# A change to a kernel

A Trainium2 kernel in Tile. Each change is traced through the code before it is run; then its result is given, and at the end why.

## The kernel

This version passes the check below. Parts that the changes do not touch are left out, as marked.

~~~python
from contextlib import ExitStack
import concourse.bass as bass
import concourse.tile as tile
from concourse import mybir
from concourse.masks import make_identity
from concourse._compat import with_exitstack
F32 = mybir.dt.float32
BF = mybir.dt.bfloat16
I32 = mybir.dt.int32
AF = mybir.ActivationFunctionType
ALU = mybir.AluOpType
AX = mybir.AxisListType
PSUM = bass.MemoryType.PSUM
DRAM = bass.MemoryType.DRAM
EPS = 1e-5
def split_edges(n_edges):
    for p in range(128, 0, -1):
        if n_edges % p == 0:
            return p, n_edges // p
@with_exitstack
def general_path(
    ctx: ExitStack,
# ... lines 23 to 34 left out
):
    nc = tc.nc
    P = 128
    N, D = x.shape
    E, A = edge_attr.shape
    L, R = weights.shape[:2]
    NT = (N + P - 1) // P
    NP = NT * P
    K = R * NP
    HI = K // P
    NLAST = N - (NT - 1) * P
    EP, ET = split_edges(E)
    S = P - 1
    T = 4 * ((E // S + 1 + 3) // 4)
    ROWS = T * S + 1
    A1 = A + 1
    W = A + 3
    PAD = float(K + 1)
    DC = D // P
    NB = (R + 1) * DC
    const = ctx.enter_context(tc.tile_pool(name="const", bufs=1))
    dram = ctx.enter_context(tc.tile_pool(name="dram", bufs=1, space=DRAM))
    table = dram.tile([ROWS, W], F32, name="table")
    attr_t = dram.tile([A1, T * P], F32, name="attr_t")
    sums = dram.tile([K, D], F32, name="sums")
    x_mid = [dram.tile([N, D], F32, name=f"x_mid{l}") for l in range(L - 1)]
    def unordered(ins, group, reason):
        tc.declare_no_dep(ins.ins, group=group, reason=reason)
        tc.add_to_no_dep_group(group, ins.ins)
    def after_all(ins, earlier):
        for e in earlier:
            tc.add_manual_dep(ins.ins, e.ins.name, mybir.DependencyInfo(
                mybir.DependencyClass.Sync, mybir.DependencyReason.DATA))
    ident = const.tile([P, P], F32, name="ident")
    make_identity(nc, ident)
    ident_b = const.tile([P, P], BF, name="ident_b")
    nc.vector.tensor_copy(ident_b, ident)
    iota_f = const.tile([P, P], F32, name="iota_f")
    nc.gpsimd.iota(iota_f, pattern=[[1, P]], base=0, channel_multiplier=0,
                   allow_small_or_imprecise_dtypes=True)
    rel = const.tile([P, P], F32, name="rel")
    nc.gpsimd.iota(rel, pattern=[[1, P]], base=0, channel_multiplier=-1,
                   allow_small_or_imprecise_dtypes=True)
    row_f = const.tile([P, 1], F32, name="row_f")
    nc.gpsimd.iota(row_f, pattern=[[1, 1]], base=0, channel_multiplier=1,
                   allow_small_or_imprecise_dtypes=True)
    before = const.tile([P, P], F32, name="before")
    nc.vector.tensor_scalar(before, rel, 0.0, None, op0=ALU.is_gt)
    after = const.tile([P, P], F32, name="after")
    nc.vector.tensor_scalar(after, rel, 0.0, None, op0=ALU.is_lt)
    shift = const.tile([P, P], F32, name="shift")
    nc.vector.tensor_scalar(shift, rel, 1.0, None, op0=ALU.is_equal)
    ones = const.tile([P, P], F32, name="ones")
    nc.vector.memset(ones, 1.0)
    b_sb = const.tile([1, L, D], F32, name="b_sb")
    nc.scalar.dma_start(b_sb, biases[None, :, :])
    ew_sb = const.tile([A1, D], F32, name="ew_sb")
    nc.scalar.dma_start(ew_sb[:A, :], edge_w)
    nc.scalar.dma_start(ew_sb[A:A1, :], edge_b[None, :])
    x0 = const.tile([P, NT, D], F32, name="x0")
# ... lines 95 to 99 left out
    inv = const.tile([P, HI], F32, name="inv")
    src_i = const.tile([P, T], I32, name="src_i")
    seg = const.tile([P, T], F32, name="seg")
    row_i = const.tile([P, T], I32, name="row_i")
    GA = 8
    with tc.tile_pool(name="keys", bufs=1) as keys, tc.tile_pool(name="hot", bufs=3) as hot, \
            tc.tile_pool(name="hist", bufs=1, space=PSUM) as hist_p:
        zero = keys.tile([P, 2048], F32, name="zero")
# ... lines 108 to 114 left out
        pad = keys.tile([P, W], F32, name="pad")
# ... lines 116 to 121 left out
        dst_i = keys.tile([EP, ET], I32, name="dst_i")
        nc.sync.dma_start(dst_i, dst.rearrange("(p t) -> p t", p=EP))
        typ_i = keys.tile([EP, ET], I32, name="typ_i")
        nc.sync.dma_start(typ_i, edge_type.rearrange("(p t) -> p t", p=EP))
        src_e = keys.tile([EP, ET], I32, name="src_e")
        nc.sync.dma_start(src_e, src.rearrange("(p t) -> p t", p=EP))
        lo_i = keys.tile([EP, ET], I32, name="lo_i")
        nc.vector.tensor_scalar(lo_i, dst_i, P - 1, None, op0=ALU.bitwise_and)
        hi_i = keys.tile([EP, ET], I32, name="hi_i")
        nc.vector.tensor_scalar(hi_i, dst_i, 7, None, op0=ALU.arith_shift_right)
        lo = keys.tile([EP, ET], BF, name="lo")
        nc.vector.tensor_copy(lo, lo_i)
        hi = keys.tile([EP, ET], BF, name="hi")
        nc.vector.scalar_tensor_tensor(hi, typ_i, float(NT), hi_i, op0=ALU.mult, op1=ALU.add)
        meta = keys.tile([EP, ET, 3], F32, name="meta")
        nc.vector.memset(meta[:, :, 0], 1.0)
        key = keys.tile([EP, ET], F32, name="key")
# ... lines 139 to 141 left out
        iota_b = keys.tile([P, HI if HI > P else P], BF, name="iota_b")
        nc.gpsimd.iota(iota_b, pattern=[[1, iota_b.shape[1]]], base=0, channel_multiplier=0,
                       allow_small_or_imprecise_dtypes=True)
        before_b = keys.tile([P, P], BF, name="before_b")
        nc.vector.tensor_copy(before_b, before)
        def one_hots(t0, g):
            oh_lo = hot.tile([EP, GA, P], BF, name="oh_lo")
            nc.vector.tensor_tensor(oh_lo[:, :g], iota_b[:EP, None, :P].to_broadcast([EP, g, P]),
                                    lo[:, t0:t0 + g, None].to_broadcast([EP, g, P]), op=ALU.is_equal)
            oh_hi = hot.tile([EP, GA, HI], BF, name="oh_hi")
            nc.vector.tensor_tensor(oh_hi[:, :g], iota_b[:EP, None, :HI].to_broadcast([EP, g, HI]),
                                    hi[:, t0:t0 + g, None].to_broadcast([EP, g, HI]), op=ALU.is_equal)
            return oh_lo, oh_hi
        count_p = hist_p.tile([P, HI], F32, name="count_p")
# ... lines 156 to 161 left out
        count = keys.tile([P, HI], F32, name="count")
        nc.vector.tensor_copy(count, count_p)
        least1 = keys.tile([P, HI], F32, name="least1")
        nc.vector.tensor_scalar(least1, count, 1.0, None, op0=ALU.max)
        nc.vector.reciprocal(inv, least1)
        run_a = keys.tile([P, HI], F32, name="run_a")
        run_b = keys.tile([P, HI], F32, name="run_b")
# ... lines 169 to 175 left out
        first_p = hist_p.tile([P, HI], F32, name="first_p")
        nc.tensor.matmul(first_p, before, count, start=True, stop=False)
        nc.tensor.matmul(first_p, ones, cur, start=False, stop=True)
        first = keys.tile([P, HI], F32, name="first")
        nc.vector.tensor_copy(first, first_p)
        used_p = hist_p.tile([P, HI], F32, name="used_p")
        nc.tensor.matmul(used_p, ident, first, start=True, stop=False, skip_group_check=True)
        place = keys.tile([EP, ET], F32, name="place")
        puts = []
        place_i = keys.tile([EP, ET], I32, name="place_i")
        with tc.tile_pool(name="rank", bufs=3) as rank, \
                tc.tile_pool(name="rank_p", bufs=2, space=PSUM) as rank_p:
            for t0 in range(0, ET, GA):
                g = min(GA, ET - t0)
                rec = rank.tile([EP, GA, W], F32, name="rec", bufs=4)
# ... lines 191 to 194 left out
                for h0 in range(0, g, 4):
                    h = min(4, g - h0)
                    row_p = rank_p.tile([P, 4, P], F32, name="row_p")
# ... lines 198 to 201 left out
                    lo_t = rank.tile([P, 4, P], F32, name="lo_t")
                    nc.vector.tensor_scalar(lo_t[:, :h, :EP], row_p[:, :h, :EP], row_f, None,
                                            op0=ALU.is_equal)
                    same = rank.tile([EP, 4, P], BF, name="same")
# ... lines 206 to 210 left out
                    for i0 in range(0, h, 2):
                        n = min(2, h - i0)
                        at_p = rank_p.tile([EP, 2, HI], F32, name="at_p")
                        for i in range(i0, i0 + n):
                            used = rank.tile([P, HI], F32, name="used", bufs=4)
# ... lines 216 to 223 left out
                        mine = rank.tile([EP, 2, HI], F32, name="mine")
# ... lines 225 to 235 left out
    with tc.tile_pool(name="prep1", bufs=1) as prep1, tc.tile_pool(name="prep", bufs=3) as prep, \
            tc.tile_pool(name="prep_p", bufs=2, space=PSUM) as prep_p:
        key1 = prep1.tile([P, T], F32, name="key1")
        for t0 in range(0, T, GA):
            g = min(GA, T - t0)
            rec = prep.tile([P, GA, W], F32, name="rec_s")
# ... lines 242 to 246 left out
            turned = prep.tile([A1, GA, P], F32, name="turned")
            for h0 in range(0, g, 4):
                h = min(4, g - h0)
                turn_p = prep_p.tile([A1, 4, P], F32, name="turn_p")
# ... lines 251 to 255 left out
        begins = prep1.tile([P, T, 2], F32, name="begins")
        for c0 in range(0, T, 512):
            c1 = min(T, c0 + 512)
            prev_p = prep_p.tile([P, 512], F32, name="prev_p")
            nc.tensor.matmul(prev_p[:, :c1 - c0], shift, key1[:, c0:c1], start=True, stop=True)
            nc.vector.tensor_tensor(begins[:, c0:c1, 0], key1[:, c0:c1], prev_p[:, :c1 - c0],
                                    op=ALU.not_equal)
            seg_p = prep_p.tile([P, 512], F32, name="prev_p")
            nc.tensor.matmul(seg_p[:, :c1 - c0], after, begins[:, c0:c1, 0], start=True, stop=True)
            nc.vector.tensor_copy(seg[:, c0:c1], seg_p[:, :c1 - c0])
        nc.vector.tensor_mul(begins[:, :, 1], begins[:, :, 0], key1)
        nowhere = prep1.tile([P, 1], F32, name="nowhere")
        nc.vector.tensor_scalar(nowhere, row_f, PAD, None, op0=ALU.add)
        minus = prep1.tile([P, 1], F32, name="minus")
        nc.vector.tensor_scalar(minus, nowhere, 1.0, -1.0, op0=ALU.add, op1=ALU.mult)
        done = prep1.tile([P, 1], F32, name="done")
        nc.vector.tensor_scalar(done, row_f, 0.0, None, op0=ALU.is_gt)
        for c0 in range(0, T, 200):
            c1 = min(T, c0 + 200)
            to_p = prep_p.tile([P, 200, 2], F32, name="to_p")
            for t0 in range(c0, c1, 4):
                h = min(4, c1 - t0)
                oh = prep.tile([P, 4, P], F32, name="oh_seg")
                nc.vector.tensor_tensor(oh[:, :h], iota_f[:, None, :].to_broadcast([P, h, P]),
                                        seg[:, t0:t0 + h, None].to_broadcast([P, h, P]), op=ALU.is_equal)
                for i in range(h):
                    nc.tensor.matmul(to_p[:, t0 + i - c0, :], oh[:, i, :], begins[:, t0 + i, :],
                                     start=True, stop=True)
            to = prep.tile([P, 200, 2], F32, name="to")
            nc.vector.tensor_copy(to[:, :c1 - c0], to_p[:, :c1 - c0])
            row_s = prep.tile([P, 200], F32, name="row_s")
            nc.vector.scalar_tensor_tensor(row_s[:, :c1 - c0], to[:, :c1 - c0, 0], minus,
                                           to[:, :c1 - c0, 1], op0=ALU.mult, op1=ALU.add)
            nc.vector.tensor_scalar(row_i[:, c0:c1], row_s[:, :c1 - c0], done, nowhere,
                                    op0=ALU.mult, op1=ALU.add)
    state = ctx.enter_context(tc.tile_pool(name="state", bufs=1))
    x_sb = state.tile([P, NT, D], F32, name="x_sb")
    edge = ctx.enter_context(tc.tile_pool(name="edge", bufs=3))
    wpool = ctx.enter_context(tc.tile_pool(name="wpool", bufs=1))
    node = ctx.enter_context(tc.tile_pool(name="node", bufs=2))
    eps = const.tile([P, 1], F32, name="eps")
    nc.vector.memset(eps, EPS)
    def edge_phase(l, x_rows, readers):
        with tc.tile_pool(name=f"edge_p{l}", bufs=3, space=PSUM) as edge_p:
            last, puts = None, []
            for t0 in range(0, T, 2):
                if t0 % GA == 0:
                    g = min(GA, T - t0)
                    at = edge.tile([A1, GA, P], F32, name="at", bufs=2)
                    nc.sync.dma_start(at[:, :g, :].rearrange("a g p -> a (g p)"),
                                      attr_t[:, t0 * P:(t0 + g) * P])
                xs = edge.tile([P, 2, D], F32, name="xs", bufs=6)
                ew_p = edge_p.tile([P, 2, D], F32, name="ew_p")
                for i in range(2):
                    t = t0 + i
                    nc.gpsimd.indirect_dma_start(
                        out=xs[:, i, :], out_offset=None, in_=x_rows[:, :],
                        in_offset=bass.IndirectOffsetOnAxis(ap=src_i[:, t:t + 1], axis=0))
                    nc.tensor.matmul(ew_p[:, i, :], at[:, t % GA, :], ew_sb, start=True, stop=True)
                oh = edge.tile([P, 2, P], F32, name="oh")
                nc.vector.tensor_tensor(oh, iota_f[:, None, :].to_broadcast([P, 2, P]),
                                        seg[:, t0:t0 + 2, None].to_broadcast([P, 2, P]), op=ALU.is_equal)
                prod = edge.tile([P, 2, D], F32, name="prod")
                nc.vector.tensor_mul(prod, ew_p, xs)
                msg = edge.tile([P, 2, D], F32, name="msg")
                nc.scalar.activation(msg, prod, AF.Relu)
                sum_p = edge_p.tile([P, 2, D], F32, name="sum_p")
                for i in range(2):
                    if last is None:
                        nc.vector.memset(msg[0:1, 0, :], 0.0)
                    else:
                        nc.vector.tensor_copy(msg[0:1, i, :], last)
                    nc.tensor.matmul(sum_p[:, i, :], oh[:, i, :], msg[:, i, :], start=True, stop=True)
                    last = sum_p[0:1, i, :]
                res = edge.tile([P, 2, D], F32, name="res", bufs=4)
                nc.scalar.activation(res, sum_p, AF.Copy)
                for i in range(2):
                    put = nc.gpsimd.indirect_dma_start(
# ... lines 334 to 338 left out
                    puts.append(put)
        return puts
    def load_weights(l):
        w_sb = wpool.tile([P, NB, D], F32, name="w_sb")
        nc.scalar.dma_start(w_sb[:, :R * DC, :], weights[l].rearrange("r (c p) e -> p (r c) e", p=P))
        nc.scalar.dma_start(w_sb[:, R * DC:, :], roots[l].rearrange("(c p) e -> p c e", p=P))
        return w_sb
    def node_phase(l, w_sb, x_in, x_out, puts):
        loads = []
        rows = sums.rearrange("(r c p) d -> c p r d", r=R, p=P)
        with tc.tile_pool(name=f"node_p{l}", bufs=2, space=PSUM) as node_p:
            for c in range(NT):
                n = P if c < NT - 1 else NLAST
                h = node.tile([P, R, D], F32, name="h", bufs=3)
                loads.append(nc.sync.dma_start(h, rows[c]))
                after_all(loads[-1], puts)
                hs = node.tile([P, R, D], F32, name="hs")
                nc.vector.tensor_mul(hs, h, inv[:, c::NT, None].to_broadcast([P, R, D]))
                t_p = node_p.tile([P, NB, P], F32, name="t_p")
                for k in range(NB):
                    r, d = divmod(k, DC)
                    block = hs[:, r, d * P:(d + 1) * P] if r < R else x_in[:, c, d * P:(d + 1) * P]
                    nc.tensor.transpose(t_p[:, k, :], block, ident)
                t_s = node.tile([P, NB, P], F32, name="t_s")
                nc.scalar.activation(t_s[:, :NB // 2], t_p[:, :NB // 2], AF.Copy)
                nc.vector.tensor_copy(t_s[:, NB // 2:], t_p[:, NB // 2:])
                o_p = node_p.tile([P, D], F32, name="o_p")
                for k in range(NB):
                    nc.tensor.matmul(o_p, t_s[:, k, :], w_sb[:, k, :], start=(k == 0), stop=False)
                nc.tensor.matmul(o_p, ones[0:1, :], b_sb[:, l, :], start=False, stop=True)
                nc.vector.scalar_tensor_tensor(x_sb[:, c, :], o_p, 0.0, x_in[:, c, :],
                                               op0=ALU.max, op1=ALU.add)
                if x_out is not None:
                    nc.scalar.dma_start(x_out[c * P:c * P + n, :], x_sb[:n, c, :])
                    continue
                y = node.tile([P, D], F32, name="y")
                nc.vector.tensor_add(y, x_sb[:, c, :], x0[:, c, :])
                stats = node.tile([P, nc.vector.BN_STATS_DIM], F32, name="stats")
                nc.vector.bn_stats(stats, y)
                mv = node.tile([P, nc.vector.BN_AGGR_DIM], F32, name="mv")
                nc.vector.bn_aggr(mv, stats)
                std = node.tile([P, 1], F32, name="std")
                nc.scalar.activation(std, mv[:, 1:2], AF.Sqrt, bias=eps)
                rstd = node.tile([P, 1], F32, name="rstd")
                nc.vector.reciprocal(rstd, std)
                o_s = node.tile([P, D], F32, name="o_s", bufs=3)
                nc.vector.tensor_scalar(o_s, y, mv[:, 0:1], rstd, op0=ALU.subtract, op1=ALU.mult)
                nc.sync.dma_start(out[c * P:c * P + n, :], o_s[:n, :])
        return loads
    readers = zeroed
    for l in range(L):
        w_sb = load_weights(l)
        puts = edge_phase(l, x if l == 0 else x_mid[l - 1], readers)
        readers = node_phase(l, w_sb, x0 if l == 0 else x_sb, x_mid[l] if l < L - 1 else None, puts)
@with_exitstack
def ordered_path(ctx, tc, x, edge_attr, weights, roots, biases, edge_w, edge_b, out, src_i, seg, place_i, consts):
    nc = tc.nc
    P = 128
    N, D = x.shape
    E, A = edge_attr.shape
    L, R = weights.shape[:2]
    NT = (N + P - 1) // P
    T = (E + P - 1) // P
    T -= T % -2
    U = T // 2
    A1 = A + 1
    DC = D // P
    UP = P // 2
    AR = UP + A1
    WK = R * WIN
    AHEAD = 8
    order, _, moved, least, most = schedule(N, E, 1)
    reach = []
    for u, (lo, hi) in enumerate(zip(least, most)):
        if u < order[0]:
            reach.append((ASIDE + lo, ASIDE + hi))
        elif lo // RING == hi // RING:
            reach.append((lo % RING, hi % RING))
        else:
            reach.append((0, RING - 1))
    ident, ones, iota_w = consts
    dram = ctx.enter_context(tc.tile_pool(name="dram_o", bufs=1, space=DRAM))
    ew_all = dram.tile([(U + 3) // 4, P, 8 * D], F32, name="ew_all")
    x_mid = [dram.tile([N, D], F32, name=f"x_mid{l}") for l in range(L - 1)]
    big = ctx.enter_context(tc.tile_pool(name="big", bufs=1))
    ew_sb = big.tile([P, D], F32, name="ew_sb")
    for row in (0, UP):
        nc.scalar.dma_start(ew_sb[row:row + A, :], edge_w)
        nc.scalar.dma_start(ew_sb[row + A:row + A1, :], edge_b[None, :])
    x_all = big.tile([P, NT, D], F32, name="x_all")
    x_root = big.tile([P, ROOTS, D], F32, name="x_root")
    acc = big.tile([P, DC + 1, R, ASIDE + 2 * P + WIN], F32, name="acc")
    inv = big.tile([P, NT, R], F32, name="inv")
    zero = big.tile([P, 1], F32, name="zero_o")
    nc.vector.memset(zero, 0.0)
    eps = big.tile([P, 1], F32, name="eps")
    nc.vector.memset(eps, EPS)
    full_ones = big.tile([P, P], BF, name="full_ones")
    nc.vector.memset(full_ones, 1.0)
    ans = [big.tile([P, 4, 2, UP], F32, name=f"an{i}") for i in range(3)]
    for an in ans:
        nc.vector.memset(an, 0.0)
        nc.vector.memset(an[:, :, :, A:A1], 1.0)
    for c in range(DC):
        nc.vector.memset(acc[:, c], 0.0)
    nc.scalar.activation(acc[:, DC].rearrange("p r n -> p (r n)"),
                         zero.to_broadcast([P, R * (ASIDE + 2 * P + WIN)]), AF.Copy)
    nc.vector.memset(x_all[:, NT - 1, :], 0.0)
    edge = ctx.enter_context(tc.tile_pool(name="edge", bufs=2))
    wpool = ctx.enter_context(tc.tile_pool(name="wpool", bufs=1))
    o_pool = ctx.enter_context(tc.tile_pool(name="o_p", bufs=1, space=PSUM))
    r_pool = ctx.enter_context(tc.tile_pool(name="r_p", bufs=1, space=PSUM))
    groups = list(dict.fromkeys(u // 4 for u in order))
    def first_of(p, n):
        return p == 0 or order[p - 1] // n != order[p] // n
    def last_of(p, n):
        return p == U - 1 or order[p + 1] // n != order[p] // n
    def load_attrs(g):
        an = ans[groups.index(g) % 3]
        t0 = 8 * g
        full = min(8, E // P - t0)
        if full > 0:
            nc.sync.dma_start(an.rearrange("p k i a -> p (k i) a")[:, :full, :A],
                              edge_attr[t0 * P:(t0 + full) * P, :].rearrange("(g p) a -> p g a", p=P))
        if 0 <= full < 8 and (t0 + full) * P < E:
            nc.sync.dma_start(an.rearrange("p k i a -> p (k i) a")[:E - (t0 + full) * P, full, :A],
                              edge_attr[(t0 + full) * P:, :])
    def load_x(c0):
        n = min(6, NT - 1 - c0)
        if n > 0:
            nc.scalar.dma_start(x_all[:, c0:c0 + n, :], x[c0 * P:(c0 + n) * P, :].rearrange("(c p) d -> p c d", p=P))
        if c0 + 6 >= NT - 1:
            last = N - (NT - 1) * P
            nc.scalar.dma_start(x_all[:last, NT - 1, :], x[N - last:, :])
    def load_root(l):
        r_sb = wpool.tile([P, DC, D], F32, name="r_sb")
        nc.sync.dma_start(r_sb, roots[l].rearrange("(c p) e -> p c e", p=P))
        b_sb = wpool.tile([P, D], F32, name="b_sb")
        nc.sync.dma_start(b_sb, biases[l:l + 1, :].to_broadcast([P, D]))
        return r_sb, b_sb
    def load_ew(l, g):
        ew = edge.tile([P, 4, 2, D], F32, name="ew_s", bufs=3)
        if l > 0:
            n = min(4, U - 4 * g)
            nc.sync.dma_start(ew[:, :n].rearrange("p k i d -> p (k i d)"), ew_all[g, :, :n * 2 * D])
        return ew
    def layer(l, r_sb, b_sb, ews, pools):
        h_pool = pools.enter_context(tc.tile_pool(name="h_p", bufs=2 if l == 0 else 5, space=PSUM))
        if l == 0:
            ew_pool = pools.enter_context(tc.tile_pool(name="ew_p", bufs=1, space=PSUM))
            t_pool = pools.enter_context(tc.tile_pool(name="turn_p", bufs=1, space=PSUM))
        LAG = 1 if l == 0 else 3
        starts = schedule(N, E, LAG)[1]
        moved = schedule(N, E, LAG)[2]
        x_rows = x if l == 0 else x_mid[l - 1]
        w_sb = wpool.tile([P, R * DC, D], F32, name="w_sb")
        CH = DC + 1 if l == 0 else DC
        xs, ew_ps, ats, ohs, h_ps, turns, o_ps, rs = {}, {}, {}, {}, {}, {}, {}, {}
        x0s, mvs, oh_bs, t_ss, places = {}, {}, {}, {}, []
        r_next, ews_next = (None, None), {}
        def gather(u):
            xs[u] = edge.tile([P, 2, D], F32, name="xs", bufs=16)
            for i in range(2):
                t = 2 * u + i
                nc.gpsimd.indirect_dma_start(
                    out=xs[u][:, i, :], out_offset=None, in_=x_rows[:, :],
                    in_offset=bass.IndirectOffsetOnAxis(ap=src_i[:, t:t + 1], axis=0))
        def store_ew(g):
            n = min(4, U - 4 * g)
            nc.sync.dma_start(ew_all[g, :, :n * 2 * D], ews[g][:, :n].rearrange("p k i d -> p (k i d)"))
        def pairs_of(q):
            return range(min(2, U - 2 * q))
        def turn(q):
            turns[q] = t_pool.tile([P, 2, P], F32, name="turn_p")
            for k in pairs_of(q):
                nc.tensor.transpose(turns[q][:, k, :], ans[groups.index(q // 2) % 3][:, q % 2 * 2 + k].rearrange("p i a -> p (i a)"),
                                    ident)
        def keep_attrs(q):
            n = len(pairs_of(q))
            ats[q] = edge.tile([AR, 2, P], F32, name="at", bufs=1)
            nc.scalar.activation(ats[q][:, :n], turns[q][:AR, :n, :], AF.Copy)
        def make_ew(q):
            ew_ps[q] = ew_pool.tile([P, 2, 2, D], F32, name="ew_p")
            for k in pairs_of(q):
                for i in range(2):
                    nc.tensor.matmul(ew_ps[q][:, i, k, :], ats[q][i * UP:i * UP + A1, k, :],
                                     ew_sb[i * UP:i * UP + A1, :], start=True, stop=True)
        def keep_ew(q):
            if q // 2 not in ews:
                ews[q // 2] = load_ew(0, q // 2)
            for k in pairs_of(q):
                nc.scalar.activation(ews[q // 2][:, q % 2 * 2 + k], ew_ps[q][:, :, k, :], AF.Copy)
        def weigh(u):
            nc.vector.tensor_mul(xs[u], ews[u // 4][:, u % 4], xs[u])
        def bound(u):
            nc.scalar.activation(xs[u], xs[u], AF.Relu)
        def one_hot(u):
            ohs[u] = edge.tile([P, 2, WK], F32, name="oh", bufs=6)
            nc.vector.tensor_tensor(ohs[u], iota_w[:, None, :].to_broadcast([P, 2, WK]),
                                    seg[:, 2 * u:2 * u + 2, None].to_broadcast([P, 2, WK]), op=ALU.is_equal)
            if l == 0:
                oh_bs[u] = edge.tile([P, 2, WK], BF, name="oh_b", bufs=6)
                nc.scalar.activation(oh_bs[u], ohs[u], AF.Copy)
        def reduce(u):
            h_ps[u] = h_pool.tile([P, DC + 1, WK], F32, name="h_p")
            for d in range(CH):
                for i in range(2):
                    nc.tensor.matmul(h_ps[u][:, d, :], xs[u][:, i, d * P:(d + 1) * P] if d < DC else full_ones,
                                     (ohs if d < DC else oh_bs)[u][:, i, :], start=(i == 0), stop=(i == 1))
        def add(u):
            if places[:1] != [u // 8]:
                u0 = u // 8 * 8
                k = min(4, -(-(U - u0) // 2))
                _, packed = nc.values_load_multi_w_load_instructions(
                    place_i[0:1, u0 // 2:u0 // 2 + k], engines=[mybir.EngineType.DVE], min_val=0, max_val=PACK * PACK - 1,
                    skip_runtime_bounds_check_because="each half is a place in acc")
                places[:] = [u // 8]
                for v in packed:
                    places.extend([v & (PACK - 1), v >> PACK.bit_length() - 1])
            place = nc.s_assert_within(places[1 + u % 8], *reach[u],
                                       skip_runtime_bounds_check_because="it is a place in acc")
            there = acc[:, :CH, :, bass.ds(place, WIN)]
            nc.vector.tensor_tensor(there, h_ps[u][:, :CH].rearrange("p c (r w) -> p c r w", r=R), there, op=ALU.add)
        def root_turn(c):
            rs[c] = r_pool.tile([P, 2, DC * P], F32, name="r_p")
            for d in range(DC):
                nc.tensor.transpose(rs[c][:, 0, d * P:(d + 1) * P], x_all[:, c, d * P:(d + 1) * P], ident)
        def root_turned(c):
            t_ss[c] = edge.tile([P, DC, P], F32, name="t_s", bufs=1)
            nc.scalar.activation(t_ss[c], rs[c][:, 0, :], AF.Copy)
        def root_mul(c):
            for d in range(DC):
                nc.tensor.matmul(rs[c][:, 1, :], t_ss[c][:, d, :], r_sb[:, d, :], start=(d == 0), stop=(d == DC - 1))
        def root_keep(c):
            nc.vector.tensor_add(x_root[:, at_root[c], :], rs[c][:, 1, :], b_sb)
            if l == L - 1:
                nc.vector.tensor_add(x_all[:, c, :], x_all[:, c, :], x0s[c])
        def node_mul(c, part):
            n = min(P, N - c * P)
            slot = slot_of(c)
            if part == 0:
                o_ps[c] = o_pool.tile([P, 4, D], F32, name="o_p")
            o_p = o_ps[c]
            for r in ((0, 1), (2,))[part]:
                for d in range(DC):
                    nc.tensor.matmul(o_p[:n, r, :], acc[:, d, r, slot:slot + n], w_sb[:, r * DC + d, :],
                                     start=(d == 0), stop=(d == DC - 1))
            if l == 0 and part == 1:
                for r in range(R):
                    nc.tensor.transpose(o_p[:n, 3, r:r + 1], acc[0:1, DC, r, slot:slot + n], ident[0:1, 0:1])
        def slot_of(c):
            return c % (RING // P) * P if c > 1 else ASIDE + c * P
        def move():
            there = acc[:, :CH, :, ASIDE + P:ASIDE + 2 * P]
            nc.vector.tensor_add(there, there, acc[:, :CH, :, P:2 * P])
        def wrap():
            nc.vector.tensor_add(acc[:, :CH, :, :WIN], acc[:, :CH, :, :WIN], acc[:, :CH, :, RING:ASIDE])
        def clear(slot):
            nc.scalar.activation(acc[:, :CH, :, slot:slot + P],
                                 zero[:, :, None, None].to_broadcast([P, CH, R, P]), AF.Copy)
            if slot == 0:
                nc.scalar.activation(acc[:, :CH, :, RING:ASIDE], zero[:, :, None, None].to_broadcast([P, CH, R, WIN]),
                                     AF.Copy)
        def node_end(c):
            n = min(P, N - c * P)
            o_p = o_ps[c]
            if l == 0:
                nc.vector.tensor_scalar(inv[:n, c, :], o_p[:n, 3, :R], 1.0, None, op0=ALU.max)
# ... lines 607 to 611 left out
            if l < L - 1:
                nc.sync.dma_start(x_mid[l][c * P:c * P + n, :], x_all[:n, c, :])
                return
            stats = edge.tile([P, nc.vector.BN_STATS_DIM], F32, name="stats")
            nc.vector.bn_stats(stats[:n], x_all[:n, c, :])
            mv = mvs[c] = edge.tile([P, nc.vector.BN_AGGR_DIM + 1], F32, name="mv")
            nc.vector.bn_aggr(mv[:n, :nc.vector.BN_AGGR_DIM], stats[:n])
            nc.scalar.activation(mv[:n, 2:3], mv[:n, 1:2], AF.Sqrt, bias=eps[:n])
        def norm(c):
            n = min(P, N - c * P)
            mv = mvs[c]
            nc.vector.reciprocal(mv[:n, 1:2], mv[:n, 2:3])
            nc.vector.tensor_scalar(x_all[:n, c, :], x_all[:n, c, :], mv[:n, 0:1], mv[:n, 1:2],
                                    op0=ALU.subtract, op1=ALU.mult)
            nc.sync.dma_start(out[c * P:c * P + n, :], x_all[:n, c, :])
        def load_x0(c):
            n = min(P, N - c * P)
            x0s[c] = edge.tile([P, D], F32, name="x0", bufs=2)
            if n < P:
                nc.vector.memset(x0s[c], 0.0)
            nc.sync.dma_start(x0s[c][:n, :], x[c * P:c * P + n, :])
        node_at = {s: c for c, s in enumerate(starts)}
        turns_of = [node_at[s] for s in sorted(node_at)]
# ... lines 635 to 643 left out
        for it in range(-9, max(starts) + 6):
            def pair(k):
                return order[it + k] if 0 <= it + k < U else None
            if pair(AHEAD) is not None:
                gather(pair(AHEAD))
            if l == 0 and pair(9) is not None and first_of(it + 9, 4):
                load_attrs(pair(9) // 4)
            if l > 0 and pair(AHEAD) is not None and pair(AHEAD) // 4 not in ews:
                ews[pair(AHEAD) // 4] = load_ew(l, pair(AHEAD) // 4)
            if l == 0 and it >= -4 and (it + 4) % 20 == 0 and (it + 4) // 20 * 6 < NT - 1:
                load_x((it + 4) // 20 * 6)
            if it == 10:
                nc.sync.dma_start(w_sb, weights[l].rearrange("r (c p) e -> p (r c) e", p=P))
            if l == L - 1 and it + 2 in root_at:
                load_x0(root_at[it + 2])
            if l < L - 1 and it == U - 10:
                r_next = load_root(l + 1)
            if l < L - 1 and U <= it < U + 2:
                ews_next[groups[it - U]] = load_ew(l + 1, groups[it - U])
            if pair(0) is not None:
                reduce(pair(0))
            if pair(3) is not None:
                weigh(pair(3))
                bound(pair(3))
            if pair(-LAG) is not None:
                add(pair(-LAG))
            if l == 0:
                for k, work in ((4, keep_ew), (5, make_ew), (6, keep_attrs), (7, turn)):
                    if pair(k) is not None and first_of(it + k, 2):
                        work(pair(k) // 2)
                if pair(3) is not None and last_of(it + 3, 4):
                    store_ew(pair(3) // 4)
            if it in root_at:
                root_turn(root_at[it])
            if it - 1 in root_at:
# ... lines 679 to 685 left out
            if it - 2 == moved:
                clear(P)
            if it + 1 in node_at and slot_of(node_at[it + 1]) == 0:
                wrap()
            if it in node_at:
# ... lines 691 to 693 left out
            if it - 3 in node_at:
                node_end(node_at[it - 3])
                clear(slot_of(node_at[it - 3]))
            if it - 4 in node_at and l == L - 1:
                norm(node_at[it - 4])
            if pair(3) is not None:
                one_hot(pair(3))
        return (*r_next, ews_next)
    with tc.manual_schedule():
        state = (*load_root(0), {})
        for l in range(L):
            with ExitStack() as pools:
                state = layer(l, *state, pools)
WIN = 40
RING = 1024
ASIDE = RING + WIN
ROOTS = 16
PACK = 2048
def schedule(N, E, lag):
    P = 128
    U = -(-E // (2 * P))
    NT = -(-N // P)
    done = []
    for c in range(NT):
        edges = E * min(1.0, (P * (c + 1) / N) ** 0.5)
        done.append(U if c == NT - 1 else min(U, -(-int(edges) // (2 * P)) + 4))
    K = -(-done[0] // 4) * 4
    order = list(range(K, U)) + list(range(K - 1, -1, -1))
    moved = done[1] - K + lag
    starts = [0] * NT
    step = moved
    for c in range(2, NT):
        step = starts[c] = max(done[c] - K + lag + 1, step + 4)
    whole = U - int(0.55 * K)
    starts[1] = max(whole + lag, step + 4)
    starts[0] = max(U + lag - 1, starts[1] + 4)
    node = lambda e: int(N * min(1.0, max(0.0, e / E)) ** 2)
    least = [node(2 * P * u - 1024) for u in range(U)]
    most = [node(2 * P * u + 1024) for u in range(U)]
    for p, u in enumerate(order, lag):
        if u >= K:
            assert all(p <= starts[c] or least[u] >= P * (c + 1) for c in range(2, NT))
            assert p <= moved or least[u] >= 2 * P
            assert all(p < starts[c] or least[u] >= P * c for c in range(8, NT, 8))
            for b in range(RING // P + 1, (most[u] + WIN - 1) // P + 1):
                assert (moved + 2 if b - RING // P == 1 else starts[b - RING // P] + 3) < p
        else:
            assert most[u] <= 2 * P and (p <= starts[1] or most[u] + WIN <= P)
    return order, starts, moved, least, most
@with_exitstack
def kernel_body(ctx, tc, x, src, dst, edge_attr, edge_type, weights, roots, biases, edge_w,
                            edge_b, out):
    nc = tc.nc
    P = 128
    N, D = x.shape
    E = src.shape[0]
    NT = (N + P - 1) // P
    J = 7
    Q = -(-E // (P * J))
    TC = Q * J
    T = (E + P - 1) // P
    T -= T % -2
    U = T // 2
    WK = 3 * WIN
    K = schedule(N, E, 1)[0][0]
    keep = ctx.enter_context(tc.tile_pool(name="keep", bufs=1))
    ident = keep.tile([P, P], F32, name="ident_o")
    make_identity(nc, ident)
    ones = keep.tile([1, P], F32, name="ones_o")
    nc.vector.memset(ones, 1.0)
    iota_w = keep.tile([P, WK], F32, name="iota_w")
    nc.gpsimd.iota(iota_w, pattern=[[1, WK]], base=0, channel_multiplier=0,
                   allow_small_or_imprecise_dtypes=True)
    src_i = keep.tile([P, TC], I32, name="src_io")
    seg = keep.tile([P, TC], F32, name="seg_o")
    place_i = keep.tile([1, (U + 1) // 2], I32, name="place_i")
    flag = keep.tile([1, 1], I32, name="flag")
    with tc.tile_pool(name="look", bufs=1) as look, tc.tile_pool(name="look_p", bufs=2, space=PSUM) as look_p:
        def by_tile(ap, pad, name, queue):
            full, rest = divmod(E, P * J)
            raw = look.tile([Q, P * J], I32, name=name + "_raw")
# ... lines 775 to 778 left out
            raw_f = look.tile([Q, J, P], F32, name=name + "_rf")
            nc.vector.tensor_copy(raw_f.rearrange("q j p -> q (j p)"), raw)
            turned = look.tile([P, Q, J], F32, name=name + "_t")
            for j0 in range(0, J, 4):
                h = min(4, J - j0)
                turn = look_p.tile([P, 4, Q], F32, name="turn")
                for j in range(h):
                    nc.tensor.transpose(turn[:, j, :], raw_f[:, j0 + j, :], ident[:Q, :Q])
                nc.scalar.activation(turned.rearrange("p q j -> p j q")[:, j0:j0 + h, :], turn[:, :h, :], AF.Copy)
            return turned.rearrange("p q j -> p (q j)")
        src_t = by_tile(src, 0, "src", nc.sync)
        dst_t = by_tile(dst, 0, "dst", nc.scalar)
        typ_t = by_tile(edge_type, 1000, "typ", nc.sync)
        base = look.tile([1, U], F32, name="base")
        nc.vector.tensor_scalar(base, dst_t[0:1, 0:2 * U:2], float(N - 1), 0.0, op0=ALU.min, op1=ALU.max)
        _, _, _, least_at, most_at = schedule(N, E, 1)
        limits = look.tile([1, 2, U], F32, name="limits")
        for k, ats in enumerate((least_at, most_at)):
            u0 = 0
            for u in range(1, U + 1):
                if u == U or ats[u] != ats[u0]:
                    nc.gpsimd.memset(limits[:, k, u0:u], float(ats[u0]))
                    u0 = u
        nc.vector.tensor_sub(limits[:, 0, :], limits[:, 0, :], base)
        nc.vector.tensor_sub(limits[:, 1, :], base, limits[:, 1, :])
        astray = look.tile([1, 1], F32, name="astray")
        nc.vector.tensor_reduce(astray, limits, AX.XY, ALU.max)
        base_p = look_p.tile([P, 512], F32, name="base_p")
        nc.tensor.matmul(base_p[:, :U], ones, base, start=True, stop=True)
        off = look.tile([P, TC], F32, name="off")
        nc.vector.tensor_tensor(off[:, :2 * U].rearrange("p (u i) -> p u i", i=2),
                                dst_t[:, :2 * U].rearrange("p (u i) -> p u i", i=2),
                                base_p[:, :U, None].to_broadcast([P, U, 2]), op=ALU.subtract)
        ends = look.tile([P, 4], F32, name="ends")
        nc.vector.memset(ends, 0.0)
        full, rest = divmod(E, P)
        nc.vector.tensor_reduce(ends[:, 0:1], off[:, :full], AX.X, ALU.max)
        nc.vector.tensor_reduce(ends[:, 2:3], off[:, :full], AX.X, ALU.min)
        if rest:
            nc.vector.tensor_copy(ends[:rest, 3:4], off[:rest, full:full + 1])
            nc.vector.tensor_copy(ends[:rest, 1:2], ends[:rest, 3:4])
            nc.vector.tensor_tensor(ends[:rest, 2:3], ends[:rest, 2:3], ends[:rest, 3:4], op=ALU.min)
        beyond = look.tile([P, 1], F32, name="beyond")
        nc.vector.tensor_tensor(beyond, ends[:, 0:1], ends[:, 1:2], op=ALU.max)
        nc.vector.tensor_scalar(beyond, beyond, float(1 - WIN), None, op0=ALU.add)
        nc.vector.scalar_tensor_tensor(beyond, ends[:, 2:3], -1.0, beyond, op0=ALU.mult, op1=ALU.max)
        beyond_p = look_p.tile([1, P], F32, name="beyond_p", bufs=1)
        nc.tensor.transpose(beyond_p, beyond, ident)
        worst = look.tile([1, 1], F32, name="worst")
        nc.vector.tensor_reduce(worst, beyond_p, AX.X, ALU.max)
# ... lines 829 to 831 left out
        base_i = look.tile([1, U + 1], I32, name="base_i")
        nc.vector.memset(base_i, 0)
        nc.vector.tensor_copy(base_i[:, :U], base)
        ring_i = look.tile([1, U + 1], I32, name="ring_i")
        nc.vector.tensor_scalar(ring_i, base_i, RING - 1, None, op0=ALU.bitwise_and)
        ring = look.tile([1, U + 1], F32, name="ring")
        nc.vector.tensor_copy(ring, ring_i)
        nc.vector.tensor_scalar(ring[:, :K], base[:, :K], float(ASIDE), None, op0=ALU.add)
        place = look.tile([1, (U + 1) // 2], F32, name="place")
# ... lines 841 to 850 left out
_INS = ['x', 'src', 'dst', 'edge_attr_32', 'edge_type_3', 'L0_gnn_weights', 'L0_gnn_roots',
        'L0_gnn_biases', 'L0_gnn_edge_w', 'L0_gnn_edge_b']
def kernel(**inputs):
# ... lines 854 to 860 left out
    for name in _INS:
        a = _np.ascontiguousarray(inputs[name])
        arrays[f"in_{name}_dram"] = a
        args.append(nc.dram_tensor(f"in_{name}_dram", a.shape, _mybir.dt.from_np(a.dtype),
                                   kind="ExternalInput").ap())
    shape = tuple(inputs["x"].shape)
    args.append(nc.dram_tensor("out_0_dram", shape, _mybir.dt.float32, kind="ExternalOutput").ap())
# ... lines 868 to 872 left out
~~~

## The check

Each version is built for the chip and then run in the instruction-level simulator with its race detector on. The run must end, and the outputs must be finite and agree with the reference within bounds. A version can fail by a data race, a semaphore race, a deadlock, NaN or inf, wrong values, a read of memory that it has not written, or a refusal by the build. The simulator fills memory that was never written with NaN and refuses most reads of bytes that still belong to an earlier tile. Tile gives a tile its slot at its first write; tiles of one tag take their slots in the order in which the code first writes them, while other ready work may be reordered; a deadlock over slots is found when the kernel is built. The race detector takes semaphore waits and drains, with what follows from them, as order. Queue order serves between TensorE's matmuls and transposes, except in the row-tile case below; on another engine it does not order a compute instruction's write after an earlier compute instruction's read, whatever the distance. It also counts as data races, when nothing orders them, two engines on one PSUM bank and 32-partition quadrant, reads included; two matmuls from different row tiles of one tiling mode into one bank and quadrant; and two Pool instructions in which different Q7 cores both read or both write the same 16 partitions, the cores being counted from each operand's start partition. A wait on an engine's compute instruction covers its earlier compute instructions. Most reads of SBUF or PSUM bytes last written under another tensor's name are refused, padding included.

## Change 1, to the kernel above

~~~diff
--- before.py
+++ after.py
@@ -404,9 +404,8 @@
     A1 = A + 1
     DC = D // P
     UP = P // 2
-    AR = UP + A1
     WK = R * WIN
-    AHEAD = 8
+    AHEAD = 9
     order, _, moved, least, most = schedule(N, E, 1)
     reach = []
     for u, (lo, hi) in enumerate(zip(least, most)):
@@ -418,7 +417,7 @@
             reach.append((0, RING - 1))
     ident, ones, iota_w = consts
     dram = ctx.enter_context(tc.tile_pool(name="dram_o", bufs=1, space=DRAM))
-    ew_all = dram.tile([(U + 3) // 4, P, 8 * D], F32, name="ew_all")
+    at_all = dram.tile([(U + GROUP - 1) // GROUP, P, GROUP * P], F32, name="at_all")
     x_mid = [dram.tile([N, D], F32, name=f"x_mid{l}") for l in range(L - 1)]
     big = ctx.enter_context(tc.tile_pool(name="big", bufs=1))
     ew_sb = big.tile([P, D], F32, name="ew_sb")
@@ -449,6 +448,7 @@
     o_pool = ctx.enter_context(tc.tile_pool(name="o_p", bufs=1, space=PSUM))
     r_pool = ctx.enter_context(tc.tile_pool(name="r_p", bufs=1, space=PSUM))
     groups = list(dict.fromkeys(u // 4 for u in order))
+    at_groups = list(dict.fromkeys(u // GROUP for u in order))
     def first_of(p, n):
         return p == 0 or order[p - 1] // n != order[p] // n
     def last_of(p, n):
@@ -476,26 +476,27 @@
         b_sb = wpool.tile([P, D], F32, name="b_sb")
         nc.sync.dma_start(b_sb, biases[l:l + 1, :].to_broadcast([P, D]))
         return r_sb, b_sb
-    def load_ew(l, g):
-        ew = edge.tile([P, 4, 2, D], F32, name="ew_s", bufs=3)
+    def pairs_in(g):
+        return min(GROUP, U - GROUP * g)
+    def load_at(l, g):
+        at = edge.tile([P, GROUP, P], F32, name="at", bufs=3)
         if l > 0:
-            n = min(4, U - 4 * g)
-            nc.sync.dma_start(ew[:, :n].rearrange("p k i d -> p (k i d)"), ew_all[g, :, :n * 2 * D])
-        return ew
-    def layer(l, r_sb, b_sb, ews, pools):
-        h_pool = pools.enter_context(tc.tile_pool(name="h_p", bufs=2 if l == 0 else 5, space=PSUM))
+            nc.sync.dma_start(at[:, :pairs_in(g)].rearrange("p k e -> p (k e)"), at_all[g, :, :pairs_in(g) * P])
+        return at
+    def layer(l, r_sb, b_sb, ats, pools):
+        h_pool = pools.enter_context(tc.tile_pool(name="h_p", bufs=2 if l == 0 else 3, space=PSUM))
+        ew_pool = pools.enter_context(tc.tile_pool(name="ew_p", bufs=1, space=PSUM))
         if l == 0:
-            ew_pool = pools.enter_context(tc.tile_pool(name="ew_p", bufs=1, space=PSUM))
             t_pool = pools.enter_context(tc.tile_pool(name="turn_p", bufs=1, space=PSUM))
-        LAG = 1 if l == 0 else 3
+        LAG = 1 if l == 0 else 2
         starts = schedule(N, E, LAG)[1]
         moved = schedule(N, E, LAG)[2]
         x_rows = x if l == 0 else x_mid[l - 1]
         w_sb = wpool.tile([P, R * DC, D], F32, name="w_sb")
         CH = DC + 1 if l == 0 else DC
-        xs, ew_ps, ats, ohs, h_ps, turns, o_ps, rs = {}, {}, {}, {}, {}, {}, {}, {}
+        xs, ew_ps, ohs, h_ps, turns, o_ps, rs = {}, {}, {}, {}, {}, {}, {}
         x0s, mvs, oh_bs, t_ss, places = {}, {}, {}, {}, []
-        r_next, ews_next = (None, None), {}
+        r_next, ats_next = (None, None), {}
         def gather(u):
             xs[u] = edge.tile([P, 2, D], F32, name="xs", bufs=16)
             for i in range(2):
@@ -503,9 +504,8 @@
                 nc.gpsimd.indirect_dma_start(
                     out=xs[u][:, i, :], out_offset=None, in_=x_rows[:, :],
                     in_offset=bass.IndirectOffsetOnAxis(ap=src_i[:, t:t + 1], axis=0))
-        def store_ew(g):
-            n = min(4, U - 4 * g)
-            nc.sync.dma_start(ew_all[g, :, :n * 2 * D], ews[g][:, :n].rearrange("p k i d -> p (k i d)"))
+        def store_at(g):
+            nc.sync.dma_start(at_all[g, :, :pairs_in(g) * P], ats[g][:, :pairs_in(g)].rearrange("p k e -> p (k e)"))
         def pairs_of(q):
             return range(min(2, U - 2 * q))
         def turn(q):
@@ -515,21 +515,19 @@
                                     ident)
         def keep_attrs(q):
             n = len(pairs_of(q))
-            ats[q] = edge.tile([AR, 2, P], F32, name="at", bufs=1)
-            nc.scalar.activation(ats[q][:, :n], turns[q][:AR, :n, :], AF.Copy)
+            g = 2 * q // GROUP
+            if g not in ats:
+                ats[g] = load_at(0, g)
+            nc.scalar.activation(ats[g][:, 2 * q % GROUP:2 * q % GROUP + n], turns[q][:, :n, :], AF.Copy)
         def make_ew(q):
             ew_ps[q] = ew_pool.tile([P, 2, 2, D], F32, name="ew_p")
             for k in pairs_of(q):
                 for i in range(2):
-                    nc.tensor.matmul(ew_ps[q][:, i, k, :], ats[q][i * UP:i * UP + A1, k, :],
+                    nc.tensor.matmul(ew_ps[q][:, i, k, :],
+                                     ats[2 * q // GROUP][i * UP:i * UP + A1, (2 * q + k) % GROUP, :],
                                      ew_sb[i * UP:i * UP + A1, :], start=True, stop=True)
-        def keep_ew(q):
-            if q // 2 not in ews:
-                ews[q // 2] = load_ew(0, q // 2)
-            for k in pairs_of(q):
-                nc.scalar.activation(ews[q // 2][:, q % 2 * 2 + k], ew_ps[q][:, :, k, :], AF.Copy)
         def weigh(u):
-            nc.vector.tensor_mul(xs[u], ews[u // 4][:, u % 4], xs[u])
+            nc.vector.tensor_mul(xs[u], ew_ps[u // 2][:, :, u % 2, :], xs[u])
         def bound(u):
             nc.scalar.activation(xs[u], xs[u], AF.Relu)
         def one_hot(u):
@@ -648,8 +646,8 @@
                 gather(pair(AHEAD))
             if l == 0 and pair(9) is not None and first_of(it + 9, 4):
                 load_attrs(pair(9) // 4)
-            if l > 0 and pair(AHEAD) is not None and pair(AHEAD) // 4 not in ews:
-                ews[pair(AHEAD) // 4] = load_ew(l, pair(AHEAD) // 4)
+            if l > 0 and pair(AHEAD) is not None and pair(AHEAD) // GROUP not in ats:
+                ats[pair(AHEAD) // GROUP] = load_at(l, pair(AHEAD) // GROUP)
             if l == 0 and it >= -4 and (it + 4) % 20 == 0 and (it + 4) // 20 * 6 < NT - 1:
                 load_x((it + 4) // 20 * 6)
             if it == 10:
@@ -659,20 +657,24 @@
             if l < L - 1 and it == U - 10:
                 r_next = load_root(l + 1)
             if l < L - 1 and U <= it < U + 2:
-                ews_next[groups[it - U]] = load_ew(l + 1, groups[it - U])
+                ats_next[at_groups[it - U]] = load_at(l + 1, at_groups[it - U])
+            two = [order[p] for p in range(it + 3, min(it + 5, U)) if order[p] // 2 == pair(3) // 2] if (
+                pair(3) is not None and first_of(it + 3, 2)) else []
+            if two:
+                make_ew(two[0] // 2)
             if pair(0) is not None:
                 reduce(pair(0))
-            if pair(3) is not None:
-                weigh(pair(3))
-                bound(pair(3))
             if pair(-LAG) is not None:
                 add(pair(-LAG))
+            for u in two:
+                weigh(u)
+                bound(u)
             if l == 0:
-                for k, work in ((4, keep_ew), (5, make_ew), (6, keep_attrs), (7, turn)):
+                for k, work in ((5, keep_attrs), (6, turn)):
                     if pair(k) is not None and first_of(it + k, 2):
                         work(pair(k) // 2)
-                if pair(3) is not None and last_of(it + 3, 4):
-                    store_ew(pair(3) // 4)
+                if pair(3) is not None and last_of(it + 3, GROUP):
+                    store_at(pair(3) // GROUP)
             if it in root_at:
                 root_turn(root_at[it])
             if it - 1 in root_at:
@@ -698,7 +700,7 @@
                 norm(node_at[it - 4])
             if pair(3) is not None:
                 one_hot(pair(3))
-        return (*r_next, ews_next)
+        return (*r_next, ats_next)
     with tc.manual_schedule():
         state = (*load_root(0), {})
         for l in range(L):
@@ -708,6 +710,7 @@
 RING = 1024
 ASIDE = RING + WIN
 ROOTS = 16
+GROUP = 8
 PACK = 2048
 def schedule(N, E, lag):
     P = 128
~~~

### Trace

1. The diff in order.
- `AR` goes and `AHEAD` becomes 9 (gather lead over tag `xs`).
- DRAM `ew_all` becomes `at_all`, `GROUP`=8 pairs per row. `at_groups` is added.
- `load_ew` becomes `load_at`: tag `at`, [P, 8, P], bufs=3.
- PSUM for l>0 becomes `h_p` 3 bufs plus `ew_p` 1. `LAG` for l>0 goes from 3 to 2.
- `store_at` replaces `store_ew`. `keep_attrs` copies all 128 rows into a group tile.
- `make_ew` reads the group tile. `keep_ew` goes, and `weigh` reads PSUM.
- The loop gets `two`, with `make_ew` before `reduce` and `weigh`/`bound` after `add`. Turns run at leads 6 and 5.
- `schedule` itself is untouched.

2. PSUM space. WK=120. The left-out input code hides D. The [P, 4, D] and [P, 2, 2, D] tiles fit eight banks with D=256, taken from here on. Layer 0: `h_p` 2×1 bank, `ew_p` 4096 B = 2, `turn_p` 1, `o_p` 2, `r_p` 1, total 8. Later layers: 3+2+2+1 = 8. It fits exactly.

3. Do the two row tiles of `make_ew` meet in a bank? Operand i=0 starts at partition 0 and i=1 at partition 64. The output is `ew_ps[q][:, i, k, :]`, and i steps 2*256*4 = 2048 B, one bank. The row tiles therefore write separate banks. With `start=True` on each matmul, the k=1 write clears written-bits only; the k=0 data stays, and nothing accumulates onto it.

4. `weigh` operand. `ew_ps[u // 2][:, :, u % 2, :]` is [P, 2, D], in the (i, D) order of `xs[u]`. It is one PSUM and one SBUF input, written to SBUF in fp32. The Trainium skill allows VectorE one tensor input from PSUM. Legal.

5. `two`. For p=0 (it=-3), `order` begins K, K+1 with K a multiple of 4, so both pairs appear. At an odd U the last ascending pair stands alone, since K-1 has another quotient. Descending, K-1 and K-2 share a quotient, and the last trip is 1, 0. Every pair is weighed once, at lead 3 or 4, before its `reduce` at lead 0.

6. `xs` and `h_p` slots. Gathers run at lead 9 and `reduce` at 0: ten live of 16. The loop starts at -9, so `pair(9)` is p=0 and no gather is lost. `h_p` for l>0: `reduce(p)`, then `add(p-2)`, three live of three. Layer 0 has two of two. `ew_p` with one slot has its readers issued before the next `make_ew`, two trips later, or one after the lone pair.

7. Attribute path of layer 0. `load_attrs` runs at lead 9, `turn` at 6, `keep_attrs` at 5, `make_ew` at 3. `keep_attrs` is issued before the next `turn` in a trip, so one `turn_p` slot works. A transpose of an [P, 128] view fills all 128 rows; `an` was memset to 0, with ones at A. The copy `turns[q][:, :n, :]` thus reads only written rows.

8. Removed waits and DRAM. The ScalarE copies out of `ew_p` are gone, and their releases now come from VectorE reads, tracked as tile accesses. The next layer's first `load_at` is at it=U, after the last `store_at` at it=U-3. `at_all` is tracked under one name.

9. `at` slots for whole groups of 8. Group n is opened at it=8n-9 for l>0, and group n-3 has its last `make_ew` near 8(n-3)+3, earlier. Preloads at U and U+1 come after the final `make_ew` at or before U-3. Whole groups fit in three slots.

10. Are the groups whole? `K = -(-done[0] // 4) * 4` aligns only to four, which matched `u // 4`. With `u // GROUP` and GROUP=8, K ≡ 4 mod 8 splits group K//8: pairs K..K+3 run first, K-4..K-1 only in the descending tail, because `order` is `range(K, U)` followed by `range(K - 1, -1, -1)`.

11. What would a split group do? Take K=68. `keep_attrs` for pairs 68 and 70 writes columns 4..7 of `ats[8]`. `last_of(it + 3, 8)` is true at p=3, and `store_at(8)` reads eight columns, 0..3 of them unwritten. Groups 9 and 10 take the other two slots, and group 11's first write needs group 8's slot if theirs are still held. In the tail `g not in ats` is false for g=8, so pair 66 writes the same tile object. Its release depends on that later write and on its `make_ew`, which in manual order stand behind group 11. That is a cycle over slots, found at build, before the unwritten columns are ever read.

12. Which K applies? N and E are not printed. By-tile loading uses J=7 with Q = ceil(E/896) at most 128 partitions; J=7 is the least that serves for E in 98305..114688, which suggests E near 100000 (U=391). WIN=40 must hold about 512·N/E nodes, so N is under about 7000. Passing SBUF: `acc` 48960 + `xs` 32768 + `ew_s` 24576 + `x_root` 16384 + about 39000 of smaller tiles ≈ 161700 B, leaving about 49 node tiles at 1036 B each. With N=5000: int(E·0.16)=16000, /256 → 63, +4 = 67, K=68, which is 4 mod 8. N=6250 gives K=60 and N=4000 gives K=76, also 4 mod 8. N=6000 gives 64, which would be clean. The sizes are inferred, so this point stays probable only.

13. `LAG`=2 asserts. `starts` and p both shift with lag. For N=5000, block 9 is first reached near p=113 while `moved`+2 is near 29. No trouble there. The root-schedule lines are left out.

14. SBUF change. `at` takes 3×4096 = 12288 B in place of 24576+1024, a fall.

15. Weighing. The row tiles, PSUM banks, lifetimes and PSUM operand all close. The open danger is the split group: if K is 4 mod 8, the build meets a slot cycle on tag `at` on every schedule, ahead of the unwritten read in `store_at`. The likeliest sizes give such a K. If K is a multiple of 8, the riskiest access is `weigh` on one `ew_p` slot, which the `two` order closes. The forecast leans to a deadlock at build.

Verdict before the run: it deadlocks (chance of passing: 42 in 100).

### Result

The version read memory that it had not written, or went out of bounds.

~~~text
RuntimeError: Attempt to read data for sbuf tensor at_1058 (id: 52) accessed memory that's partially uninitialized
~~~

## Trying a fix

Steps 10 and 11 found it: `at_1058` is likely the split group's tile, "partially uninitialized" when `store_at` reads eight columns, four unwritten; no slot deadlock stopped the build. Groups must divide K. `GROUP = 4` does so without moving the asserts in `schedule`.

~~~diff
--- before.py
+++ after.py
@@ -711,5 +711,5 @@
 ASIDE = RING + WIN
 ROOTS = 16
-GROUP = 8
+GROUP = 4
 PACK = 2048
 def schedule(N, E, lag):
~~~

K is a multiple of four, so every group is visited in one run and `store_at` reads only columns that `keep_attrs` wrote. A later layer opens a group at lead 9, after the last `make_ew` of the group three before, even beside a short last group, so three slots of `at` serve. The tiles shrink. What remains is a fault hidden behind this read, in the PSUM operand of `weigh` or in the left-out root lines under `LAG` 2. Chance of passing: 84 in 100.

The patched version passed the check.

The patched version passed, in the simulator and not on a chip. That bears out the split group; K itself stays unprinted. The patch cures the fault: with `GROUP = 4` each group is contiguous in `order` and is stored once, after all its columns. It gives up the eight-pair tiles and transfers, while the stored attributes and the weighing from PSUM stay. Rounding K to `GROUP` in `schedule` is another place to mend, and it would have to keep the asserts there true.

## Why change 1 failed

The deciding rule is the check's own: a read of memory that the version has not written fails. `store_at` reads all columns of its group, so each of them has to be written before `last_of` first holds for that group. Before the change the stored tiles held four pairs, `u // 4`, and K is rounded to a multiple of 4, so no group straddled the turning point of `order`.

Chip (not run): the group is stored again at the end of its tail run, before the next layer loads it. That overwrites the stale columns in `at_all` if the slot kept its contents. The tile's release depends on the later write, as step 11 says, so the slot keeps its contents, and no harm from the early store is expected.

The trace in hindsight. Steps 10 and 11 found the split group and even the unwritten columns. Step 11 then set that read aside: "That is a cycle over slots, found at build, before the unwritten columns are ever read." It assumed that the late write by pair 66 holds the slot and that the build would refuse. The run contradicts the refusal, since a program was built and simulated. Step 15 repeats the error where it says that the build meets a slot cycle "on every schedule, ahead of the unwritten read in `store_at`". The read needed no slot reasoning, and ranking it first would have given the right result.

Step 12's values of K recount correctly, but the sizes are inferred, and 512·N/E below 40 at E near 100000 bounds N by about 7800, not 7000. Step 8 has a small slip: the last `store_at` is at it=U-4, where it+3 equals U-1, not at U-3. Its conclusion, that the store precedes the loads at it=U, stands.

To carry over. When a change enlarges the group that a tile holds, check every constant that aligns the visiting order to the old group size, and check that a store of the whole tile comes only after each of its columns is written.
